# A change to a kernel

A Trainium2 kernel in Tile for eight cores. Each change is traced through the code before it is run; then its result is given, and at the end why.

## The inputs

From the reference program:

~~~python
kernel_name = 'mk_seq_postln_d1_jaxref_r2_a32420'
~~~

The reference program's inputs, by name, type and shape, before any split over the cores:

~~~text
L0_attn_x: bfloat16 [1, 8192, 512]
L0_attn_W_in: bfloat16 [512, 1536]
L0_attn_b_in: bfloat16 [1536]
L0_attn_short_w: bfloat16 [1536, 3]
L0_attn_short_b: bfloat16 [1536]
L0_attn_W1: bfloat16 [3, 64]
L0_attn_b1: bfloat16 [64]
L0_attn_f1: bfloat16 [64]
L0_attn_W2: bfloat16 [64, 64]
L0_attn_b2: bfloat16 [64]
L0_attn_f2: bfloat16 [64]
L0_attn_W3: bfloat16 [64, 512]
L0_attn_b3: bfloat16 [512]
L0_attn_filter_bias: bfloat16 [512]
L0_attn_W_out: bfloat16 [512, 512]
L0_attn_b_out: bfloat16 [512]
L0_ffn_controller: bfloat16 [512, 32, 4]
L0_ffn_f1: bfloat16 [512, 32, 4, 32]
L0_ffn_bias: bfloat16 [32, 4, 32]
L0_ffn_f2: bfloat16 [32, 4, 32, 512]
~~~

## The kernel

This version passes the check below. Lines that stand in the diff are not repeated here, as marked.

~~~python
import math
import numpy as np
import ml_dtypes
from concourse import mybir
import concourse.bass as bass
from concourse.kernels.custom_comms.mesh import tile_mesh_alltoall_device, tile_mesh_allgather_device
L = 8192
N = 2 * L
D = 512
G8 = [list(range(8))]
BF = mybir.dt.bfloat16
F32 = mybir.dt.float32
ACT = mybir.ActivationFunctionType
ALU = mybir.AluOpType
AX = mybir.AxisListType
MAGIC = 12582912.0
def input_shard_spec():
    return {}
def _bf(a):
    return np.ascontiguousarray(a).astype(ml_dtypes.bfloat16)
def _constants():
    n1 = np.arange(64)[:, None]
    k1 = np.arange(64)[None]
    f1 = np.exp(-2j * np.pi * n1 * (k1 + 0.5) / 128)
    F1 = _bf(np.concatenate([f1.real, f1.imag], axis=1))
    n2 = np.arange(128)[:, None, None]
    kk = np.arange(64)[None, :, None]
    k2 = np.arange(128)[None, None]
    g = np.exp(-2j * np.pi * ((n2 * (2 * kk + 1 + 256 * k2)) % (2 * N)) / (2 * N))
    G = _bf(np.stack([g.real, g.imag], axis=2).reshape(128, 64 * 256))
    a = np.arange(128)
    f = np.exp(2j * np.pi * ((a[:, None] * a[None]) % 128) / 128)
    F = _bf(np.concatenate([f.real, f.imag], axis=1))
    k = np.arange(64)[:, None, None]
    t1 = np.arange(128)[None, :, None]
    t2 = np.arange(64)[None, None]
    th = 2 * np.pi * (((t1 + 128 * t2) * (2 * k + 1)) % (2 * N)) / (2 * N)
    H = _bf(np.stack([2.0 / N * np.cos(th), -2.0 / N * np.sin(th)], axis=1).reshape(128, 128 * 64))
    j = (L - 1 - np.arange(L)).astype(np.float32)
    t = (j / np.float32(L - 1)).astype(np.float32)
    ang = (np.float32(2.0 * math.pi) * j / np.float32(L)).astype(np.float32)
    phase = (np.float32(0.0001) * ang).astype(np.float32)
    c = np.cos(phase).astype(np.float32)
    s = (-np.sin(phase)).astype(np.float32)
    def split(v, n):
        out = []
        r = v.astype(np.float32)
        for _ in range(n):
            h = r.astype(ml_dtypes.bfloat16)
            out.append(h)
            r = r - h.astype(np.float32)
        return out
    pe = np.stack(split(t, 3) + split(c, 3) + split(s, 3))
    PE = np.ascontiguousarray(pe.reshape(9, 8, 1024).transpose(1, 0, 2))
    pc = np.zeros((8, 128, 16), np.float32)
    for r in range(8):
        for n in range(8):
            pc[r, :, n] = -t[1024 * r + 128 * n + np.arange(128)]
        pc[r, :, 8] = 0.0 if r == 0 else 1.0
    dmax, dmin = (math.log(0.01) / 0.3, math.log(0.01) / 1.5)
# ... lines 61 to 83 stand in the diff
        cur = [0]
        def at(shape, dt, name, off):
# ... lines 86 to 243 stand in the diff
            nc.tensor.transpose(
                tps[:, 24 + 12 * a : 36 + 12 * a],
                rowW[:].rearrange("m (p a) -> m a p", a=3)[:, a, :],
                ident[0:12, 0:12],
# ... lines 248 to 262 stand in the diff
            for k in range(4):
                nc.tensor.transpose(tp4[:, k, :], xres[:, T, 128 * k : 128 * k + 128], ident)
# ... lines 265 to 301 stand in the diff
                            lhsT=uT[:, m, 128 * n + a : 128 * n + a + 128],
                            rhs=dg[:, 3 * m + a, :],
                            start=False,
                            stop=(ct == 3 and a == 2),
                            skip_group_check=True,
                        )
# ... lines 308 to 405 stand in the diff
                for t in range(8):
                    for q in range(2):
                        t1 = 64 * h + 32 * q + 8 * tb + t
                        nc.tensor.matmul(
                            p[64 * q : 64 * q + 64, t, :], lhsT=C[:, t1, :], rhs=H[:, t1, :], start=True, stop=True
                        )
                dst = Ys[h][:].rearrange("p s (u t) -> p t s u", t=32)[:, 8 * tb : 8 * tb + 8]
                src = p[:].rearrange("p t (s u) -> p t s u", u=8)
                for hh in range(2):
                    tsl = slice(4 * hh, 4 * hh + 4)
                    if hh == 0:
# ... lines 417 to 424 stand in the diff
            nc.vector.bn_stats(st[:], p[:])
            nc.vector.bn_aggr(mv[:], st[:])
            rs = sp.tile([128, 2], F32, name="rs")
            nc.scalar.activation(rs[:, 0:1], mv[:, 1:2], ACT.Sqrt, bias=epst[:])
# ... lines 429 to 446 stand in the diff
                p = ps([128, 512])
                nc.tensor.matmul(p[:], lhsT=ident, rhs=xres[:, T, :], start=True, stop=False)
                nc.tensor.matmul(p[:], lhsT=ones[:], rhs=borow[:], start=False, stop=False)
                for k in range(4):
# ... lines 451 to 467 stand in the diff
                lt[:],
                mx[:].unsqueeze(2).broadcast_to([128, 16, 32]),
                op=ALU.is_equal,
            )
# ... lines 472 to 478 stand in the diff
                banks = [ps([128, 4, 128]) for _ in range(4)]
                for k in range(4):
                    for g in range(4):
                        nc.tensor.matmul(
                            banks[g][:, k, :],
                            lhsT=x1[32 * g : 32 * g + 32, T, 128 * k : 128 * k + 128],
                            rhs=pm[32 * g : 32 * g + 32, t, :],
                            start=True,
                            stop=True,
                            tile_position=(32 * g, 0),
                        )
                for g in range(4):
                    dst = dT[h][:, :, :, 4 * t + g]
                    if g % 2 == 0:
# ... lines 493 to 498 stand in the diff
                    b = 8 * b8 + bb
                    nc.tensor.matmul(
                        p[:, bb], lhsT=fb[:], rhs=ident[0:32, b : b + 1].broadcast_to([32, 64]), start=True, stop=False
                    )
                    for k in range(4):
                        nc.tensor.matmul(
                            p[:, bb],
                            lhsT=f1w[:, k, 128 * b : 128 * b + 128],
                            rhs=dT[h][:, k, 4 * b : 4 * b + 4, :],
                            start=False,
                            stop=k == 3,
                        )
                nc.vector.scalar_tensor_tensor(
# ... lines 512 to 518 stand in the diff
            for c in range(16):
                p = ps([128, 512])
                for bp in range(2):
                    nc.tensor.matmul(
                        p[64 * bp : 64 * bp + 64, :], lhsT=inn[h][:, 2 * c + bp, :], rhs=f2w[:, 2 * c + bp, :], start=True, stop=True
                    )
                st2 = sp.tile([128, 512], BF, name="st2")
                if c % 2 == 0:
                    nc.scalar.copy(st2[:], p[:])
# ... lines 528 to 533 stand in the diff
                for g in range(4):
                    gs = slice(32 * g, 32 * g + 32)
                    nc.tensor.matmul(p[gs, :], lhsT=ident[:, gs], rhs=x1[:, T, :], start=True, stop=False)
                for g in range(4):
                    gs = slice(32 * g, 32 * g + 32)
                    nc.tensor.matmul(
                        p[gs, :],
                        lhsT=pmT[h][:, 128 * t + 32 * g : 128 * t + 32 * g + 32],
                        rhs=int2[h][:, 4 * t + g, :],
                        start=False,
# ... lines 544 to 549 stand in the diff
                og[:, 4 * h : 4 * h + 4, :].rearrange("p t d -> p (t d)"),
                "R p c -> S R p c",
                replica_groups=G8,
            )
            ov = out[0, :, :].rearrange("(r a t h q i) d -> h q a r t i d", r=8, a=2, t=4, h=2, q=2, i=32)
            for t in range(4):
                q, a = t // 2, t % 2
                for r in range(8):
                    (nc.sync if r % 2 == 0 else nc.scalar).dma_start(
# ... lines 559 to 563 stand in the diff
~~~

## The check

Each version is built for the chip and then run in the instruction-level simulator with its race detector on. The run must end, and the outputs must be finite and agree with the reference within bounds. A version can fail by a data race, a semaphore race, a deadlock, NaN or inf, wrong values, a read of memory that it has not written, or a refusal by the build. The simulator fills memory that was never written with NaN and refuses most reads of bytes that still belong to an earlier tile. Tile gives a tile its slot at its first write; tiles of one tag take their slots in the order in which the code first writes them, while other ready work may be reordered; a deadlock over slots is found when the kernel is built. The race detector takes semaphore waits and drains, with what follows from them, as order. Queue order serves between TensorE's matmuls and transposes, except in the row-tile case below; on another engine it does not order a compute instruction's write after an earlier compute instruction's read, whatever the distance. It also counts as data races, when nothing orders them, two engines on one PSUM bank and 32-partition quadrant, reads included; two matmuls from different row tiles of one tiling mode into one bank and quadrant; and two Pool instructions in which different Q7 cores both read or both write the same 16 partitions, the cores being counted from each operand's start partition. A wait on an engine's compute instruction covers its earlier compute instructions. Most reads of SBUF or PSUM bytes last written under another tensor's name are refused, padding included.

## Change 1, to the kernel above

~~~diff
--- before.py
+++ after.py
@@ -61,23 +61,24 @@
     deltas = np.abs(np.linspace(dmax, dmin, D).astype(np.float32)).astype(np.float32)
     DL = np.ascontiguousarray(np.broadcast_to(deltas, (128, D)))
     tie = np.linspace(0.0, 1e-6, 32).astype(np.float32)
-    TIE = np.ascontiguousarray(np.broadcast_to(tie, (128, 32)))
+    TIE = np.broadcast_to(tie, (128, 32))
     ident = np.eye(128)
     bd = (np.arange(128)[:, None] // 32 == (np.arange(64)[None] // 16)).astype(np.float32)
-    IM = _bf(np.concatenate([ident, bd], axis=1))
-    return dict(F1=F1, G=G, F=F, H=H, PE=PE, PC=pc, DL=DL, TIE=TIE, IM=IM)
+    F1p = np.concatenate([F1, np.zeros((64, 128), F1.dtype)], axis=0)
+    CB = np.concatenate([_bf(ident), _bf(bd), F1p, F], axis=1)
+    CF = np.ascontiguousarray(np.concatenate([DL, TIE], axis=1))
+    return dict(CB=CB, CF=CF, G=G, H=H, PE=PE, PC=pc)
 def kernel(tc, ins, outs):
     nc = tc.nc
     out = outs[0]
     cn = {k: nc.inline_tensor(v, "hyc_" + k) for k, v in _constants().items()}
-    i = {k[3:] if False else k: v for k, v in ins.items()}
+    i = ins
     x = i["L0_attn_x"]
     KB = 1024
     with (
         tc.sbuf_pool(name="main", bufs=1) as mp,
         tc.sbuf_pool(name="tmp", bufs=2) as tp,
-        tc.sbuf_pool(name="small", bufs=2) as sp,
-        tc.sbuf_pool(name="sp1", bufs=1) as sp1,
+        tc.sbuf_pool(name="small", bufs=4) as sp,
         tc.psum_pool(name="ps", bufs=8) as pp,
         tc.tile_pool(name="dr", bufs=1, space=bass.MemoryType.DRAM) as dp,
     ):
@@ -86,158 +87,145 @@
             return mp.tile(shape, dt, name=name, offset=int(off))
         def persist(shape, dt, name):
             sz = int(np.prod(shape[1:])) * mybir.dt.size(dt)
-            sz = (sz + 31) // 32 * 32
             t = at(shape, dt, name, cur[0])
-            cur[0] += sz
+            cur[0] += (sz + 31) // 32 * 32
             return t
         def ps(shape, dt=F32):
             return pp.tile(shape, dt, name="ps", tag="ps")
         pid = nc.sync.partition_id()
-        F1 = persist([64, 128], BF, "F1")
-        Fc = persist([128, 256], BF, "Fc")
-        IM = persist([128, 192], BF, "IM")
-        ident = IM[:, 0:128]
-        TIE = persist([128, 32], F32, "TIE")
+        CB = persist([128, 576], BF, "CB")
+        ident = CB[:, 0:128]
+        bdmask = CB[:, 128:192]
+        F1 = CB[0:64, 192:320]
+        Fc = CB[:, 320:576]
+        CF = persist([128, 544], F32, "CF")
+        DL = CF[:, 0:512]
+        TIE = CF[:, 512:544]
         PC = persist([128, 16], F32, "PC")
-        pe = persist([9, 1024], BF, "pe")
         W1e = persist([9, 64], BF, "W1e")
         W2b = persist([64, 64], BF, "W2b")
         W2f = persist([64, 64], F32, "W2f")
         hv = persist([64, 4], BF, "hv")
         hvf = persist([64, 4], F32, "hvf")
-        W3e = persist([65, 512], BF, "W3e")
         rowA = persist([24, 128], BF, "rowA")
         rowW = persist([12, 384], BF, "rowW")
         vec = persist([128, 60], F32, "vec")
-        sbrow = persist([1, 1024], BF, "sbrow")
-        borow = persist([1, 512], BF, "borow")
-        ones = persist([1, 128], BF, "ones")
         fbias = persist([128, 1], BF, "fbias")
         fbiasf = persist([128, 1], F32, "fbiasf")
+        epst = persist([128, 1], F32, "epst")
+        ones = persist([1, 128], BF, "ones")
+        borow = persist([1, 512], BF, "borow")
+        fb = persist([32, 128], BF, "fb")
         ctrl = persist([128, 4, 128], BF, "ctrl")
-        xh = persist([2, 512], BF, "xh")
         xres = persist([128, 8, 512], BF, "xres")
-        x0s = persist([128, 4, 4, 256], BF, "x0s")
         WO = persist([128, 4, 512], BF, "WO")
-        fb = persist([32, 128], BF, "fb")
-        epst = persist([128, 1], F32, "epst")
-        P0 = (cur[0] + 1023) // 1024 * 1024
-        oG = P0
-        oK = oG + 32 * KB
-        o1 = oK + 16 * KB
-        G = at([128, 64, 256], BF, "G", oG)
-        Ks = at([128, 64, 2, 64], BF, "Ks", oK)
-        uT = at([128, 12, 1028], BF, "uT", o1)
-        oxT = o1 + 25 * KB
-        xT = at([128, 4, 1028], BF, "xT", oxT)
-        oW = oxT + 8 * KB + 512
-        Win = at([128, 4, 1536], BF, "Win", oW)
-        odg = oW + 12 * KB
-        dg = at([128, 36, 128], BF, "dg", odg)
-        ovx = odg + 9 * KB
-        kt = at([128, 8, 512], BF, "kt", ovx)
-        oA = ovx + 11 * KB
-        DL = at([128, 512], F32, "DL", oA + 20 * KB)
-        oX = oA + 24 * KB
-        xinK = at([64, 128, 64], BF, "xinK", oX)
-        oEnd = oX + 16 * KB
+        Wx0 = persist([128, 4, 4, 128], BF, "Wx0")
+        dg0 = persist([128, 12, 128], BF, "dg0")
+        rX = cur[0]
+        xT = persist([128, 4, 1028], BF, "xT")
+        cur[0] = (cur[0] + 1023) // 1024 * 1024
+        def region(kb):
+            o = cur[0]
+            cur[0] += int(kb * KB)
+            return o
+        rF = region(32.25)
+        rG = region(32)
+        rK = region(16)
+        rZ = region(32)
+        rA = region(24)
+        rS = region(17)
+        uT = at([128, 8, 1028], BF, "uT", rF)
+        Wvx = at([128, 4, 1024], BF, "Wvx", rF + 16 * KB + 128)
+        dg = at([128, 24, 128], BF, "dg", rF + 24 * KB + 128)
+        sbrow = at([1, 1024], BF, "sbrow", rF + 30 * KB + 128)
+        G = at([128, 64, 256], BF, "G", rG)
+        xinK = at([64, 128, 64], BF, "xinK", rK)
+        xinX = at([64, 128, 64], BF, "xinX", rZ)
+        kt = at([128, 8, 512], BF, "kt", rZ + 16 * KB)
+        vx = at([128, 8, 512], BF, "vx", rZ + 24 * KB)
+        pe = at([9, 1024], BF, "pe", rA + 16 * KB)
+        W3e = at([65, 512], BF, "W3e", rA + 18 * KB)
+        h2 = at([65, 1024], BF, "h2", rA + 20 * KB)
+        xh = at([2, 512], BF, "xh", rA + 22 * KB)
+        Wst = at([128, 4, 512], BF, "Wst", rS)
         ld = nc.sync.dma_start
+        ld2 = nc.scalar.dma_start
+        W1 = i["L0_attn_W1"]
         ld(out=pe[:], in_=cn["PE"][bass.ds(pid, 1), :, :].rearrange("a k t -> (a k) t"))
-        W1 = i["L0_attn_W1"]
-        for r in range(3):
-            ld(out=W1e[3 * r : 3 * r + 3, :], in_=W1[r : r + 1, :].broadcast_to([3, 64]))
-        ld(out=W2b[:], in_=i["L0_attn_W2"][:, :])
+        ld2(out=W1e[:], in_=W1[:, :].unsqueeze(1).broadcast_to([3, 3, 64]))
         for c, nme in enumerate(("b1", "f1", "b2", "f2")):
-            ld(out=hv[:, c : c + 1], in_=i["L0_attn_" + nme][:].rearrange("(p o) -> p o", o=1))
-        ld(out=PC[:], in_=cn["PC"][bass.ds(pid, 1), :, :].rearrange("a p c -> (a p) c"))
-        ld(out=IM[:], in_=cn["IM"][:, :])
+            ld2(out=hv[:, c : c + 1], in_=i["L0_attn_" + nme][:].rearrange("(p o) -> p o", o=1))
+        ld2(out=W2b[:], in_=i["L0_attn_W2"][:, :])
         xv = x[0, bass.ds(pid * 1024, 1024), :].rearrange(
             "(a t h q i) d -> h q a t i d", a=2, t=4, h=2, q=2, i=32
         )
+        ld2(out=CB[:], in_=cn["CB"][:, :])
         for T in range(8):
             h, q, a = T // 4, (T // 2) % 2, T % 2
-            for t in range(4):
-                nc.sync.dma_start(out=xres[32 * t : 32 * t + 32, T, :], in_=xv[h, q, a, t])
+            ld(out=xres[:, T, :], in_=xv[h, q, a])
+        Wv = i["L0_attn_W_in"]
+        pid7 = (pid + 7) % 8
+        ld(out=xh[:], in_=x[0, bass.ds(pid7 * 1024 + 1022, 2), :])
+        for k in range(4):
+            ld(out=Wvx[:, k, :], in_=Wv[128 * k : 128 * k + 128, 512:1536])
+        ld(out=PC[:], in_=cn["PC"][bass.ds(pid, 1), :, :].rearrange("a p c -> (a p) c"))
+        ld(out=CF[:], in_=cn["CF"][:, :])
         ld(out=W3e[0:64, :], in_=i["L0_attn_W3"][:, :])
         ld(out=W3e[64:65, :], in_=i["L0_attn_b3"][:].rearrange("(o d) -> o d", o=1))
-        ld(out=DL[:], in_=cn["DL"][:, :])
-        Wv = i["L0_attn_W_in"]
-        for k in range(4):
-            nc.scalar.dma_start(out=Win[:, k, :], in_=Wv[128 * k : 128 * k + 128, :])
-        Wx0 = at([128, 4, 4, 128], BF, "Wx0", oEnd)
-        for k in range(4):
-            wsrc = Win[:, k, 0:512].rearrange("p (r m j) -> p m r j", r=8, m=4, j=16)
-            for m in range(4):
-                nc.gpsimd.tensor_copy(Wx0[:, k, m, :].rearrange("p (r j) -> p r j", j=16), wsrc[:, m])
-        pid7 = (pid + 7) % 8
-        ld(out=xh[:], in_=x[0, bass.ds(pid7 * 1024 + 1022, 2), :])
-        def chrows(v, dst, r0):
-            ld(out=dst[r0 + 4 : r0 + 12, 0:128], in_=v[512:1536].rearrange("(m p) -> m p", p=128))
-            for k in range(4):
-                ld(
-                    out=dst[r0 + k : r0 + k + 1, 0:128],
-                    in_=v[0:512].rearrange("(o r k j) -> k o r j", o=1, r=8, k=4, j=16)[k],
-                )
-        chrows(i["L0_attn_b_in"], rowA, 0)
-        chrows(i["L0_attn_short_b"], rowA, 12)
+        def chrows(v, r0):
+            ld(out=rowA[r0 + 4 : r0 + 12, :], in_=v[512:1536].rearrange("(m p) -> m p", p=128))
+            ld(out=rowA[r0 : r0 + 4, :], in_=v[0:512].rearrange("(r k j) -> k r j", r=8, k=4, j=16))
+        chrows(i["L0_attn_b_in"], 0)
+        chrows(i["L0_attn_short_b"], 12)
         sw = i["L0_attn_short_w"]
         ld(out=rowW[4:12, :], in_=sw[512:1536, :].rearrange("(m p) a -> m (p a)", p=128))
-        for k in range(4):
-            ld(
-                out=rowW[k : k + 1, :],
-                in_=sw[0:512, :].rearrange("(o r k j) a -> k o r (j a)", o=1, r=8, k=4, j=16)[k],
-            )
+        ld(out=rowW[0:4, :], in_=sw[0:512, :].rearrange("(r k j) a -> k r (j a)", r=8, k=4, j=16))
         ld(out=sbrow[:], in_=i["L0_attn_short_b"][512:1536].rearrange("(o d) -> o d", o=1))
+        for c in range(4):
+            ld(out=G[:, 16 * c : 16 * c + 16, :], in_=cn["G"][:, 4096 * c : 4096 * c + 4096].rearrange("p (k c) -> p k c", c=256))
+        ld(out=Wst[:], in_=Wv[:, 0:512].rearrange("(k p) c -> p k c", p=128))
         ld(out=borow[:], in_=i["L0_attn_b_out"][:].rearrange("(o d) -> o d", o=1))
         fbv = i["L0_attn_filter_bias"][bass.ds(pid * 64, 64)].rearrange("(p o) -> p o", o=1)
         ld(out=fbias[0:64, :], in_=fbv)
         ld(out=fbias[64:128, :], in_=fbv)
-        ld(out=F1[:], in_=cn["F1"][:, :])
-        for c in range(4):
-            ld(out=G[:, 16 * c : 16 * c + 16, :], in_=cn["G"][:, 4096 * c : 4096 * c + 4096].rearrange("p (k c) -> p k c", c=256))
-        ld(out=Fc[:], in_=cn["F"][:, :])
-        wov = i["L0_attn_W_out"][:, :].rearrange("(r k j) o -> r k j o", r=8, k=4, j=16)
-        for r in range(8):
-            for k in range(4):
-                ld(out=WO[16 * r : 16 * r + 16, k, :], in_=wov[r, k])
+        wov = i["L0_attn_W_out"][:, :].rearrange("(r k j) o -> k r j o", r=8, k=4, j=16)
+        for k in range(4):
+            ld(out=WO[:, k, :], in_=wov[k])
         ld(out=ctrl[:], in_=i["L0_ffn_controller"][:, :, :].rearrange("(k p) e s -> p k (e s)", p=128))
-        ld(out=TIE[:], in_=cn["TIE"][:, :])
         ld(out=fb[:], in_=i["L0_ffn_bias"][:, :, :].rearrange("e s f -> e (s f)"))
         nc.vector.memset(ones[:], 1.0)
+        nc.vector.memset(epst[:], 1e-5)
+        nc.vector.memset(h2[64:65, :], 1.0)
         nc.vector.tensor_copy(W2f[:], W2b[:])
         nc.vector.tensor_copy(hvf[:], hv[:])
-        nc.vector.tensor_scalar(hvf[:, 1:2], hvf[:, 1:2], 1.0 / (2 * math.pi), None, op0=ALU.mult)
-        nc.vector.tensor_scalar(hvf[:, 3:4], hvf[:, 3:4], 1.0 / (2 * math.pi), None, op0=ALU.mult)
-        nc.vector.tensor_tensor(hvf[:, 0:1], hvf[:, 0:1], hvf[:, 1:2], op=ALU.mult)
-        nc.vector.tensor_tensor(hvf[:, 2:3], hvf[:, 2:3], hvf[:, 3:4], op=ALU.mult)
-        h2 = at([65, 1024], BF, "h2", oA + 22 * KB)
-        nc.vector.memset(h2[64:65, :], 1.0)
+        nc.vector.tensor_scalar(hvf[:, 1:4:2], hvf[:, 1:4:2], 1.0 / (2 * math.pi), None, op0=ALU.mult)
+        nc.vector.tensor_tensor(hvf[:, 0:4:2], hvf[:, 0:4:2], hvf[:, 1:4:2], op=ALU.mult)
+        def sin_layer(z, col, c, dst):
+            zf = at([64, 512], F32, "zf%d%d" % (c, col), rA + 2 * KB * c)
+            rd = at([64, 512], F32, "rd%d%d" % (c, col), rA + 4 * KB + 2 * KB * c)
+            nc.vector.tensor_scalar(
+                zf[:], z, hvf[:, col + 1 : col + 2], hvf[:, col : col + 1], op0=ALU.mult, op1=ALU.add
+            )
+            nc.vector.tensor_scalar(rd[:], zf[:], MAGIC, -MAGIC, op0=ALU.add, op1=ALU.add)
+            nc.vector.tensor_tensor(zf[:], zf[:], rd[:], op=ALU.subtract)
+            nc.scalar.activation(dst, zf[:], ACT.Sin, scale=6.2831845)
+        h1 = [at([64, 512], F32, "h1%d" % c, rA + 8 * KB + 2 * KB * c) for c in range(2)]
         for c in range(2):
-            cs = slice(512 * c, 512 * c + 512)
-            def sin_layer(z, col, dst):
-                zf = at([64, 512], F32, "zf%d%d" % (c, col), oA + 2 * KB * c + 8 * KB * (col // 2))
-                rd = at([64, 512], F32, "rd%d%d" % (c, col), oA + 4 * KB + 2 * KB * c + 8 * KB * (col // 2))
-                nc.vector.tensor_scalar(
-                    zf[:], z, hvf[:, col + 1 : col + 2], hvf[:, col : col + 1], op0=ALU.mult, op1=ALU.add
-                )
-                nc.vector.tensor_scalar(rd[:], zf[:], MAGIC, -MAGIC, op0=ALU.add, op1=ALU.add)
-                nc.vector.tensor_tensor(zf[:], zf[:], rd[:], op=ALU.subtract)
-                nc.scalar.activation(dst, zf[:], ACT.Sin, scale=6.2831845)
             z1 = ps([64, 512])
-            nc.tensor.matmul(z1[:], lhsT=W1e[:], rhs=pe[:, cs], start=True, stop=True)
-            h1 = at([64, 512], F32, "h1%d" % c, oA + 16 * KB + 2 * KB * c)
-            sin_layer(z1[:], 0, h1[:])
+            nc.tensor.matmul(z1[:], lhsT=W1e[:], rhs=pe[:, 512 * c : 512 * c + 512], start=True, stop=True)
+            sin_layer(z1[:], 0, c, h1[c][:])
+        for c in range(2):
             z2 = ps([64, 512])
-            nc.tensor.matmul(z2[:], lhsT=W2f[:], rhs=h1[:], start=True, stop=True)
-            sin_layer(z2[:], 2, h2[0:64, cs])
+            nc.tensor.matmul(z2[:], lhsT=W2f[:], rhs=h1[c][:], start=True, stop=True)
+            sin_layer(z2[:], 2, c, h2[0:64, 512 * c : 512 * c + 512])
         for n in range(8):
-            dec = at([128, 512], F32, "dec%d" % n, oA + 2 * KB * n)
-            nc.scalar.activation(dec[:], DL[:], ACT.Exp, scale=PC[:, n : n + 1])
+            dec = at([128, 512], F32, "dec%d" % n, rA + 2 * KB * n)
+            nc.scalar.activation(dec[:], DL, ACT.Exp, scale=PC[:, n : n + 1])
             kp = ps([128, 512])
             nc.tensor.matmul(kp[:], lhsT=h2[:, 128 * n : 128 * n + 128], rhs=W3e[:], start=True, stop=True)
             nc.vector.tensor_tensor(kt[:, n, :], kp[:], dec[:], op=ALU.mult)
         A2A = "R p n (S c) -> S (R n) p c"
-        tile_mesh_einops(tc, xinK[:], kt[:], A2A)
+        exchange(tc, xinK[:], kt[:], A2A)
         tps = ps([128, 64], BF)
         nc.tensor.transpose(tps[:, 0:24], rowA[:], ident[0:24, 0:24])
         for a in range(3):
@@ -248,15 +236,18 @@
             )
         nc.vector.tensor_copy(vec[:], tps[:, 0:60])
         nc.vector.tensor_copy(fbiasf[:], fbias[:])
-        for m in range(12):
+        def diag(m, a):
+            return dg0[:, 3 * m + a, :] if m < 4 else dg[:, 3 * (m - 4) + a, :]
+        for m in range(4, 16):
+            m = m % 12
             for a in range(3):
                 nc.gpsimd.tensor_scalar(
-                    dg[:, 3 * m + a, :], ident, vec[:, 24 + 12 * a + m : 25 + 12 * a + m], None, op0=ALU.mult
+                    diag(m, a), ident, vec[:, 24 + 12 * a + m : 25 + 12 * a + m], None, op0=ALU.mult
                 )
         for k in range(4):
-            hp = ps([128, 8], BF)
-            nc.tensor.transpose(hp[:, 0:2], xh[:, 128 * k : 128 * k + 128], ident[0:2, 0:2])
-            nc.vector.tensor_copy(xT[:, k, 0:2], hp[:, 0:2])
+            wsrc = Wst[:, k, :].rearrange("p (r m j) -> p m r j", r=8, m=4, j=16)
+            for m in range(4):
+                nc.gpsimd.tensor_copy(Wx0[:, k, m, :].rearrange("p (r j) -> p r j", j=16), wsrc[:, m])
         for T in range(8):
             h, q, a = T // 4, (T // 2) % 2, T % 2
             tp4 = ps([128, 4, 128], BF)
@@ -265,37 +256,44 @@
             dst = xT[:, :, 2:1026].rearrange("p k (a t h q i) -> p k a t h q i", a=2, t=4, h=2, q=2, i=32)[:, :, a, :, h, q, :]
             src = tp4[:].rearrange("p k (t i) -> p k t i", i=32)
             for k in range(4):
-                eng = nc.vector if k % 2 == 0 else nc.scalar
-                (nc.vector.tensor_copy if k % 2 == 0 else nc.scalar.copy)(dst[:, k], src[:, k])
+                if k < 2:
+                    nc.vector.tensor_copy(dst[:, k], src[:, k])
+                else:
+                    nc.scalar.copy(dst[:, k], src[:, k])
+        hp = ps([128, 4, 2], BF)
+        for k in range(4):
+            nc.tensor.transpose(hp[:, k, :], xh[:, 128 * k : 128 * k + 128], ident[0:2, 0:2])
+        nc.vector.tensor_copy(xT[:, :, 0:2], hp[:])
         def wcols(m, k):
-            if m < 4:
-                return Wx0[:, k, m, :]
-            return Win[:, k, 128 * m : 128 * m + 128]
-        def u_tile(m):
-            for c in range(2):
-                up = ps([128, 512])
+            return Wx0[:, k, m, :] if m < 4 else Wvx[:, k, 128 * (m - 4) : 128 * (m - 4) + 128]
+        def u_chunk(dst, m, c):
+            up = ps([128, 512])
+            for k in range(4):
+                nc.tensor.matmul(
+                    up[:], lhsT=wcols(m, k), rhs=xT[:, k, 2 + 512 * c : 514 + 512 * c], start=k == 0, stop=k == 3
+                )
+            o = dst[:, 2 + 512 * c : 514 + 512 * c]
+            if m % 3 < 2:
+                nc.scalar.activation(o, up[:], ACT.Identity, bias=vec[:, m : m + 1])
+            else:
+                nc.vector.tensor_scalar(o, up[:], vec[:, m : m + 1], None, op0=ALU.add)
+        def u_halo(dst, ms):
+            p = ps([128, 8, 2])
+            for mi, m in enumerate(ms):
                 for k in range(4):
-                    nc.tensor.matmul(
-                        up[:], lhsT=wcols(m, k), rhs=xT[:, k, 2 + 512 * c : 514 + 512 * c], start=k == 0, stop=k == 3
-                    )
-                nc.scalar.activation(uT[:, m, 2 + 512 * c : 514 + 512 * c], up[:], ACT.Identity, bias=vec[:, m : m + 1])
-            hp = ps([128, 8])
-            for k in range(4):
-                nc.tensor.matmul(hp[:, 0:2], lhsT=wcols(m, k), rhs=xT[:, k, 0:2], start=k == 0, stop=k == 3)
-            nc.vector.tensor_scalar(
-                uT[:, m, 0:2], hp[:, 0:2], vec[:, m : m + 1], PC[:, 8:9], op0=ALU.add, op1=ALU.mult
-            )
-        for m in range(4, 12):
-            u_tile(m)
-        vx = at([128, 8, 512], BF, "vx", ovx)
-        for n in range(8):
+                    nc.tensor.matmul(p[:, mi, :], lhsT=wcols(m, k), rhs=xT[:, k, 0:2], start=k == 0, stop=k == 3)
+            for mi, m in enumerate(ms):
+                nc.vector.tensor_scalar(
+                    dst[:, mi, 0:2], p[:, mi, :], vec[:, m : m + 1], PC[:, 8:9], op0=ALU.add, op1=ALU.mult
+                )
+        def conv_vx(n):
             pv = [ps([128, 512]) for _ in range(2)]
             for s in range(2):
                 nc.tensor.matmul(
                     pv[s][:], lhsT=ones[:], rhs=sbrow[:, 512 * s : 512 * s + 512], start=True, stop=False, skip_group_check=True
                 )
                 for ct in range(4):
-                    m = 4 + 4 * s + ct
+                    m = 4 * s + ct
                     for a in range(3):
                         nc.tensor.matmul(
                             pv[s][:, 128 * ct : 128 * ct + 128],
@@ -308,98 +306,107 @@
             x1s = tp.tile([128, 512], BF, name="x1s")
             nc.scalar.copy(x1s[:], pv[0][:])
             nc.vector.tensor_tensor(vx[:, n, :], pv[1][:], x1s[:], op=ALU.mult)
-        def s1(xin, A):
-            for c4 in range(16):
+        u_halo(uT, range(4, 12))
+        for c in range(2):
+            for m in range(4, 12):
+                u_chunk(uT[:, m - 4, :], m, c)
+            for n in range(4 * c, 4 * c + 4):
+                conv_vx(n)
+        sent = exchange(tc, xinX[:], vx[:], A2A)
+        f1w = at([128, 4, 4096], BF, "f1w", rF)
+        f1v = i["L0_ffn_f1"][:, :, :, :].rearrange("(k p) e s f -> p k (e s f)", p=128)
+        for k in range(4):
+            after(tc, ld(out=f1w[:, k, :], in_=f1v[:, k, :]), sent)
+        def s1(xin, A, hc):
+            for c4 in range(8):
                 p = ps([128, 4, 2, 64])
                 for c in range(4):
-                    nc.tensor.matmul(
-                        p[:, c], lhsT=xin[:, :, 4 * c4 + c], rhs=F1[:], start=True, stop=True
-                    )
+                    nc.tensor.matmul(p[:, c], lhsT=xin[:, :, 32 * hc + 4 * c4 + c], rhs=F1, start=True, stop=True)
                 dst = A[:, :, 1:3, 4 * c4 : 4 * c4 + 4].rearrange("p k r c -> p c r k")
                 for r in range(2):
                     if r == 0:
                         nc.scalar.copy(dst[:, :, r], p[:, :, r])
                     else:
                         nc.vector.tensor_copy(dst[:, :, r], p[:, :, r])
-            for k4 in range(4):
-                ksl = slice(16 * k4, 16 * k4 + 16)
+            for k4 in range(2):
+                ksl = slice(32 * k4, 32 * k4 + 32)
                 nc.vector.tensor_scalar(A[:, ksl, 0, :], A[:, ksl, 2, :], -1.0, None, op0=ALU.mult)
-        def s2(A, k4):
-            p = ps([128, 4, 2, 64])
-            for kk in range(4):
-                k = 4 * k4 + kk
+        def s2(A, k8):
+            p = ps([128, 8, 2, 32])
+            for kk in range(8):
+                k = 8 * k8 + kk
                 nc.tensor.matmul(p[:, kk], lhsT=G[:, k, 0:128], rhs=A[:, k, 1:3, :], start=True, stop=False)
                 nc.tensor.matmul(p[:, kk], lhsT=G[:, k, 128:256], rhs=A[:, k, 0:2, :], start=False, stop=True)
             return p
-        AK = at([128, 64, 3, 64], BF, "AK", oA)
-        s1(xinK, AK)
-        for k4 in range(16):
-            p = s2(AK, k4)
-            ksl = slice(4 * k4, 4 * k4 + 4)
-            nc.scalar.copy(Ks[:, ksl, 0:2, :], p[:])
-        xinX = at([64, 128, 64], BF, "xinX", oX)
-        tile_mesh_einops(tc, xinX[:], vx[:], A2A)
-        for m in range(4):
-            u_tile(m)
-        for c in range(2):
-            for m in range(4):
-                p = ps([128, 512])
-                for a in range(3):
-                    nc.tensor.matmul(
-                        p[:], lhsT=dg[:, 3 * m + a, :], rhs=uT[:, m, 512 * c + a : 512 * c + a + 512], start=a == 0, stop=a == 2
-                    )
-                src = p[:].rearrange("p (t b i) -> p b t i", t=4, b=4, i=32)
-                dst = x0s[:, :, m, 128 * c : 128 * c + 128].rearrange("p b (t i) -> p b t i", i=32)
-                nc.scalar.activation(dst, src, ACT.Identity, bias=vec[:, 12 + m : 13 + m])
-        AXt = at([128, 64, 3, 64], BF, "AX", oA)
-        s1(xinX, AXt)
-        ZA = at([128, 64, 2, 64], BF, "ZA", oW)
-        ZB = at([128, 64, 2, 64], BF, "ZB", oW + 16 * KB)
-        for q8 in range(8):
-            Xq = tp.tile([128, 8, 2, 64], BF, name="Xq")
-            for kk in range(2):
-                p = s2(AXt, 2 * q8 + kk)
-                nc.scalar.copy(Xq[:, 4 * kk : 4 * kk + 4], p[:])
-            ksl = slice(8 * q8, 8 * q8 + 8)
-            P1 = tp.tile([128, 8, 2, 64], BF, name="P1")
-            P2 = tp.tile([128, 8, 2, 64], BF, name="P2")
-            for r in range(2):
-                nc.vector.tensor_tensor(P1[:, :, r], Xq[:, :, r], Ks[:, ksl, 0, :], op=ALU.mult)
-                nc.vector.tensor_tensor(P2[:, :, r], Xq[:, :, r], Ks[:, ksl, 1, :], op=ALU.mult)
-            nc.vector.tensor_tensor(ZA[:, ksl, 0, :], P1[:, :, 0], P2[:, :, 1], op=ALU.subtract)
-            nc.vector.tensor_tensor(ZA[:, ksl, 1, :], P1[:, :, 1], P2[:, :, 0], op=ALU.add)
-            nc.vector.tensor_copy(ZB[:, ksl, 1, :], ZA[:, ksl, 0, :])
-            nc.vector.tensor_scalar(ZB[:, ksl, 0, :], ZA[:, ksl, 1, :], -1.0, None, op0=ALU.mult)
-        H = at([128, 128, 64], BF, "H", o1)
-        ld(out=H[:], in_=cn["H"][:, :].rearrange("p (t u) -> p t u", u=64))
-        f2w = at([128, 32, 512], BF, "f2w", oG)
+        AK = [at([128, 64, 3, 32], BF, "AK%d" % hc, rA + 12 * KB * hc) for hc in range(2)]
+        Ks = [at([128, 64, 2, 32], BF, "Ks%d" % hc, rS + 8 * KB * hc) for hc in range(2)]
+        for hc in range(2):
+            s1(xinK, AK[hc], hc)
+        for hc in range(2):
+            for k8 in range(8):
+                p = s2(AK[hc], k8)
+                ksl = slice(8 * k8, 8 * k8 + 8)
+                if k8 % 2 == 0:
+                    nc.scalar.copy(Ks[hc][:, ksl], p[:])
+                else:
+                    nc.vector.tensor_copy(Ks[hc][:, ksl], p[:])
+        H = at([128, 128, 64], BF, "H", rK)
+        after(tc, ld(out=H[:], in_=cn["H"][:, :].rearrange("p (t u) -> p t u", u=64)), sent)
+        AXt = [at([128, 64, 3, 32], BF, "AX%d" % hc, rA + 12 * KB * hc) for hc in range(2)]
+        ZA = [at([128, 64, 2, 32], BF, "ZA%d" % hc, rZ + 16 * KB * hc) for hc in range(2)]
+        ZB = [at([128, 64, 2, 32], BF, "ZB%d" % hc, rZ + 16 * KB * hc + 8 * KB) for hc in range(2)]
+        C = at([128, 128, 64], BF, "C", rA)
+        def mult(hc):
+            for q in range(4):
+                Xq = tp.tile([128, 16, 2, 32], BF, name="Xq")
+                for kk in range(2):
+                    p = s2(AXt[hc], 2 * q + kk)
+                    nc.scalar.copy(Xq[:, 8 * kk : 8 * kk + 8], p[:])
+                ksl = slice(16 * q, 16 * q + 16)
+                K_, za, zb = Ks[hc], ZA[hc], ZB[hc]
+                P1 = tp.tile([128, 16, 2, 32], BF, name="P1")
+                P2 = tp.tile([128, 16, 2, 32], BF, name="P2")
+                for r in range(2):
+                    nc.vector.tensor_tensor(P1[:, :, r], Xq[:, :, r], K_[:, ksl, 0, :], op=ALU.mult)
+                    nc.vector.tensor_tensor(P2[:, :, r], Xq[:, :, r], K_[:, ksl, 1, :], op=ALU.mult)
+                nc.vector.tensor_tensor(za[:, ksl, 0, :], P1[:, :, 0], P2[:, :, 1], op=ALU.subtract)
+                nc.vector.tensor_tensor(za[:, ksl, 1, :], P1[:, :, 1], P2[:, :, 0], op=ALU.add)
+                nc.gpsimd.tensor_copy(zb[:, ksl, 1, :], za[:, ksl, 0, :])
+                nc.gpsimd.tensor_scalar(zb[:, ksl, 0, :], za[:, ksl, 1, :], -1.0, None, op0=ALU.mult)
+        def s3(hc):
+            for c4 in range(8):
+                p = ps([128, 4, 128])
+                for c in range(4):
+                    ch = 4 * c4 + c
+                    for z, f in ((ZA, 0), (ZB, 128)):
+                        nc.tensor.matmul(
+                            p[:, c],
+                            lhsT=z[hc][:, :, :, ch].rearrange("p k r -> p (k r)"),
+                            rhs=Fc[:, f : f + 128],
+                            start=f == 0,
+                            stop=f > 0,
+                        )
+                dst = C[:, :, 32 * hc + 4 * c4 : 32 * hc + 4 * c4 + 4].rearrange("p t c -> p c t")
+                if c4 % 2 == 0:
+                    nc.scalar.copy(dst, p[:])
+                else:
+                    nc.vector.tensor_copy(dst, p[:])
+        for hc in range(2):
+            s1(xinX, AXt[hc], hc)
+        mult(0)
+        mult(1)
+        s3(0)
+        s3(1)
+        f2w = at([128, 32, 512], BF, "f2w", rG)
         f2v = i["L0_ffn_f2"][:, :, :, :].rearrange("(b e) s f d -> (e s f) b d", b=32)
         for k in range(4):
-            nc.sync.dma_start(out=f2w[:, 8 * k : 8 * k + 8, :], in_=f2v[:, 8 * k : 8 * k + 8, :])
-        C = at([128, 128, 64], BF, "C", oA)
-        for c4 in range(16):
-            p = ps([128, 4, 128])
-            for c in range(4):
-                ch = 4 * c4 + c
-                nc.tensor.matmul(
-                    p[:, c], lhsT=ZA[:, :, :, ch].rearrange("p k r -> p (k r)"), rhs=Fc[:, 0:128], start=True, stop=False
-                )
-                nc.tensor.matmul(
-                    p[:, c], lhsT=ZB[:, :, :, ch].rearrange("p k r -> p (k r)"), rhs=Fc[:, 128:256], start=False, stop=True
-                )
-            dst = C[:, :, 4 * c4 : 4 * c4 + 4].rearrange("p t c -> p c t")
-            nc.scalar.copy(dst[:, 0:2], p[:, 0:2])
-            nc.vector.tensor_copy(dst[:, 2:4], p[:, 2:4])
-        f1w = at([128, 4, 4096], BF, "f1w", oW)
-        f1v = i["L0_ffn_f1"][:, :, :, :].rearrange("(k p) e s f -> p k (e s f)", p=128)
-        for k in range(4):
-            nc.sync.dma_start(out=f1w[:, k, :], in_=f1v[:, k, :])
-        yin = [at([128, 8, 256], BF, "yin%d" % h, oX + 8 * KB + 4 * KB * h) for h in range(2)]
-        Ys = [at([128, 8, 256], BF, "Y%d" % h, oX + 4 * KB * h) for h in range(2)]
-        yg = [at([128, 2, 4, 256], BF, "yg%d" % h, o1 + 16 * KB + 4 * KB * h) for h in range(2)]
-        x1 = xres
-        og = xres
-        gdr = [dp.tile([8, 128, 2048], BF, name="gdr%d" % h) for h in range(2)]
+            ld(out=f2w[:, 8 * k : 8 * k + 8, :], in_=f2v[:, 8 * k : 8 * k + 8, :])
+        Ys = [at([128, 8, 256], BF, "Y%d" % h, rZ + 4 * KB * h) for h in range(2)]
+        yin = [at([128, 8, 256], BF, "yin%d" % h, rZ + 8 * KB + 4 * KB * h) for h in range(2)]
+        yg = [at([128, 2, 4, 256], BF, "yg%d" % h, rZ + 16 * KB + 4 * KB * h) for h in range(2)]
+        x1T = [at([128, 4, 512], BF, "x1T%d" % h, rZ + 24 * KB + 4 * KB * h) for h in range(2)]
+        uT0 = at([128, 4, 1028], BF, "uT0", rS)
+        x0s = [at([128, 2, 4, 256], BF, "x0s%d" % h, rS + 8.25 * KB + 4 * KB * h) for h in range(2)]
         for h in range(2):
             for tb in range(4):
                 p = ps([128, 8, 64])
@@ -417,8 +424,27 @@
                         nc.scalar.activation(dst[:, tsl], src[:, tsl], ACT.Identity, bias=fbiasf[:])
                     else:
                         nc.vector.tensor_scalar(dst[:, tsl], src[:, tsl], fbiasf[:], None, op0=ALU.add)
-            tile_mesh_einops(tc, yin[h][:], Ys[h][:], "R (a j) S c -> S (R j) a c", sizes={"j": 16})
-        nc.vector.memset(epst[:], 1e-5)
+            exchange(tc, yin[h][:], Ys[h][:], "R (a j) S c -> S (R j) a c", sizes={"j": 16})
+        u_halo(uT0, range(4))
+        for c in range(2):
+            for m in range(4):
+                u_chunk(uT0[:, m, :], m, c)
+            for m in range(4):
+                p = ps([128, 512])
+                for a in range(3):
+                    nc.tensor.matmul(
+                        p[:], lhsT=diag(m, a), rhs=uT0[:, m, 512 * c + a : 512 * c + a + 512], start=a == 0, stop=a == 2
+                    )
+                src = p[:].rearrange("p (t b q i) -> p b q t i", t=4, b=2, q=2, i=32)
+                for h in range(2):
+                    dst = x0s[h][:, :, m, 128 * c : 128 * c + 128].rearrange("p q (t i) -> p q t i", i=32)
+                    if h == 0:
+                        nc.scalar.activation(dst, src[:, h], ACT.Identity, bias=vec[:, 12 + m : 13 + m])
+                    else:
+                        nc.vector.tensor_scalar(dst, src[:, h], vec[:, 12 + m : 13 + m], None, op0=ALU.add)
+        x1 = xres
+        og = xres
+        gdr = [dp.tile([8, 128, 2048], BF, name="gdr%d" % h) for h in range(2)]
         def layernorm(p, dst):
             st = sp.tile([128, 6], F32, name="st")
             mv = sp.tile([128, 2], F32, name="mv")
@@ -429,18 +455,20 @@
             nc.vector.reciprocal(rs[:, 0:1], rs[:, 0:1])
             nc.vector.tensor_scalar(rs[:, 1:2], mv[:, 0:1], rs[:, 0:1], -1.0, op0=ALU.mult, op1=ALU.mult)
             nc.scalar.activation(dst, p[:], ACT.Identity, scale=rs[:, 0:1], bias=rs[:, 1:2])
-        x1T = [at([128, 4, 512], BF, "x1T%d" % h, o1 + 24 * KB + 4 * KB * h) for h in range(2)]
-        dT = [at([128, 4, 128, 16], BF, "dT%d" % h, (oK, oA)[h]) for h in range(2)]
-        pmT = [at([128, 512], BF, "pmT%d" % h, oEnd + KB * h) for h in range(2)]
-        inn = [at([128, 32, 64], BF, "inn%d" % h, oA + 16 * KB + 4 * KB * h) for h in range(2)]
-        int2 = [at([128, 16, 512], BF, "int2%d" % h, (o1, oX)[h]) for h in range(2)]
-        for h in range(2):
+        dT = [at([128, 4, 128, 16], BF, "dT%d" % h, (rA, rK)[h]) for h in range(2)]
+        inn = [at([128, 32, 64], BF, "inn%d" % h, rA + 16 * KB + 4 * KB * h) for h in range(2)]
+        int2 = [at([128, 16, 512], BF, "int2%d" % h, (rZ, rS)[h]) for h in range(2)]
+        pmT = [at([128, 512], BF, "pmT%d" % h, rX + KB * h) for h in range(2)]
+        pms = [at([128, 4, 128], BF, "pm%d" % h, rX + 2 * KB + KB * h) for h in range(2)]
+        lts = [at([128, 16, 32], F32, "lt%d" % h, rX + 4 * KB + 2 * KB * h) for h in range(2)]
+        def attn_out(h):
             nc.vector.tensor_tensor(
                 yg[h][:].rearrange("p q k t -> p (q k) t"),
                 yin[h][:],
-                x0s[:, 2 * h : 2 * h + 2].rearrange("p q k t -> p (q k) t"),
+                x0s[h][:].rearrange("p q k t -> p (q k) t"),
                 op=ALU.mult,
             )
+            pt = []
             for t in range(4):
                 T = 4 * h + t
                 q, a = t // 2, t % 2
@@ -451,17 +479,22 @@
                     nc.tensor.matmul(
                         p[:], lhsT=yg[h][:, q, k, 128 * a : 128 * a + 128], rhs=WO[:, k, :], start=False, stop=k == 3
                     )
-                layernorm(p, x1[:, T, :])
+                pt.append(p)
+            for t in range(4):
+                layernorm(pt[t], x1[:, 4 * h + t, :])
+            for t in range(4):
+                T = 4 * h + t
                 tq = ps([128, 4, 128], BF)
                 for k in range(4):
                     nc.tensor.transpose(tq[:, k, :], x1[:, T, 128 * k : 128 * k + 128], ident)
                 nc.vector.tensor_copy(x1T[h][:, :, 128 * t : 128 * t + 128], tq[:])
+        def route(h):
             lp = ps([128, 16, 32])
             for k in range(4):
                 nc.tensor.matmul(lp[:], lhsT=ctrl[:, k, :], rhs=x1T[h][:, k, :], start=k == 0, stop=k == 3)
-            lt = sp1.tile([128, 16, 32], F32, name="lt")
-            mx = tp.tile([128, 16], F32, name="mx")
-            nc.vector.tensor_tensor(lt[:], lp[:], TIE[:].unsqueeze(1).broadcast_to([128, 16, 32]), op=ALU.add)
+            lt = lts[h]
+            mx = sp.tile([128, 16], F32, name="mx")
+            nc.vector.tensor_tensor(lt[:], lp[:], TIE.unsqueeze(1).broadcast_to([128, 16, 32]), op=ALU.add)
             nc.vector.tensor_reduce(mx[:], lt[:], axis=AX.X, op=ALU.max)
             nc.vector.tensor_tensor(
                 pmT[h][:].rearrange("p (g i) -> p g i", i=32),
@@ -472,7 +505,7 @@
             pq = ps([128, 4, 128], BF)
             for t in range(4):
                 nc.tensor.transpose(pq[:, t, :], pmT[h][:, 128 * t : 128 * t + 128], ident)
-            pm = at([128, 4, 128], BF, "pm%d" % h, oEnd + 2 * KB + KB * h)
+            pm = pms[h]
             nc.vector.tensor_copy(pm[:], pq[:])
             for t in range(4):
                 T = 4 * h + t
@@ -493,6 +526,7 @@
                         nc.scalar.copy(dst, banks[g][:])
                     else:
                         nc.vector.tensor_copy(dst, banks[g][:])
+        def experts(h):
             for b8 in range(4):
                 p = ps([128, 8, 64])
                 for bb in range(8):
@@ -512,7 +546,7 @@
                     inn[h][:, 8 * b8 : 8 * b8 + 8, :],
                     p[:],
                     0.0,
-                    IM[:, 128:192].unsqueeze(1).broadcast_to([128, 8, 64]),
+                    bdmask.unsqueeze(1).broadcast_to([128, 8, 64]),
                     op0=ALU.max,
                     op1=ALU.mult,
                 )
@@ -528,6 +562,7 @@
                 else:
                     nc.vector.tensor_copy(st2[:], p[:])
                 nc.sync.dma_start(out=int2[h][8 * c : 8 * c + 8, :, :], in_=st2[:])
+        def combine(h):
             for t in range(4):
                 T = 4 * h + t
                 p = ps([128, 512])
@@ -544,6 +579,7 @@
                         stop=True,
                     )
                 layernorm(p, og[:, T, :])
+        def store(h):
             tile_mesh_allgather_device(
                 tc,
                 gdr[h][:],
@@ -559,5 +595,19 @@
                         out=ov[h, q, a, r],
                         in_=gdr[h][r, :, 512 * t : 512 * t + 512].rearrange("(t i) d -> t i d", i=32),
                     )
-def tile_mesh_einops(tc, dst, src, pattern, sizes=None):
-    tile_mesh_alltoall_device(tc, dst, src, pattern, sizes=sizes, replica_groups=G8)
+        for f in (attn_out, route, experts, combine, store):
+            for h in range(2):
+                f(h)
+def exchange(tc, dst, src, pattern, sizes=None):
+    with tc.collective(replica_groups=G8, shared_outs=[dst], sems=1) as cc:
+        (recv,) = cc.sems
+        inc = cc.remote_dma_broadcast_einops(dst, src, remote_sem=recv, rearrange=pattern, sizes=sizes)
+        cc.wait_inc(recv, inc, acquire=[dst])
+        return cc.last_trigger
+def after(tc, inst, trigger):
+    tc.add_manual_dep(
+        inst.ins,
+        trigger.ins.name,
+        mybir.DependencyInfo(mybir.DependencyClass.Sync, mybir.DependencyReason.DATA),
+        reason="keep the weight load behind the exchange",
+    )
~~~

### Trace

1. The diff by hunk.
 - `_constants`: F1, ident, bd and F are packed into `CB` (bf16), DL and TIE into `CF` (fp32).
 - Pools: `small` goes to 4 buffers, `sp1` is dropped.
 - Layout: new persistent tiles, then `rX`, `xT` and regions rF, rG, rK, rZ, rA, rS.
 - Loads: several DMAs merged, some moved to the scalar queue; `Wst` and `Wvx` replace `Win`.
 - Filter MLP: `h1`, `zf`, `rd` move; the two chunks are split by layer.
 - Diagonals: `dg0` (m<4) and `dg` (m 4..11).
 - Short conv: `u_chunk`, `u_halo`, `conv_vx` replace `u_tile`.
 - Spectral part: channels split in halves `hc`; the ZB work moves to Pool.
 - x0 branch: `uT0` and `x0s[h]`, after the y exchanges.
 - Tail: `attn_out`, `route`, `experts`, `combine`, `store`, each run for h=0 and then h=1.
 - Collectives: `exchange` and `after` replace the all-to-all helper.

2. Does it fit? Persistent bytes: CB 1152, CF 2176 (3328), PC 64, W1e 128, W2b 128, W2f 256, hv 32, hvf 32 (3968), rowA 256, rowW 768, vec 256, fbias/fbiasf/epst 96 (5344), ones 256, borow 1024, fb 256, ctrl 1024 (7904), xres 8192, WO 4096, Wx0 4096, dg0 3072 (27360 = rX), xT 8224 (35584), rounded to 35840. Regions 32.25+32+16+32+24+17 = 153.25 KiB = 156928, end 192768. `tmp`: (1024+3·2048)·2 = 14336. `small`: (32·3+64+1024)·4 = 4736. Sum 211840. The Trainium skill's SBUF page gives about 208 KiB usable, 212992. The old layout sums the same way to 212800, so the new one is smaller. Closed.

3. Do parts of one region collide while live?
 - rF: uT 16448 B, Wvx from 16 KiB+128 for 8 KiB, dg 6 KiB to 30 KiB+128, sbrow 2 KiB to 32 KiB+128, inside 32 KiB+256.
 - rZ: xinX 0–16, kt 16–24, vx 24–32.
 - rA early: zf 0–4, rd 4–8, h1 8–12, pe 16, W3e 18, h2 20–22, xh 22–23.
 - rS late: uT0 8224 B, x0s from 8448 to 16640, under 17 KiB.
 - rX: pmT 0–2, pms 2–4, lts 4–8, inside xT's 8224 B.
 None overlap among tiles live together.

4. Is any old tile used after its successor is first written? That could deadlock the build.
 - `dec` follows both sin layers and the z2 matmuls that read h1.
 - AK over dec, pe, h2, xh: `s1(xinK...)` follows the kp matmuls and the `hp` transposes of xh.
 - f1w over uT, Wvx, dg, sbrow: its loads follow the last `conv_vx(7)`. The later x0 branch uses `Wx0` in `u_chunk(uT0...)` and `diag(m<4)`, which is dg0, in its own matmuls, both persistent.
 - AX over AK: after all 16 `s2(AK...)` calls. H over xinK: after `s1(xinK)`.
 - ZA0/ZB0 over xinX: both `s1(xinX...)` calls precede `mult(0)`. ZA1/ZB1 over kt and vx: both exchanges precede them.
 - C over AX: `s3(0)` follows `mult(1)`. This is the tight one, as C covers 16 KiB and reaches into AX1 at 12 KiB; the order `mult(0) mult(1) s3(0)` closes it.
 - Ys, yin, yg and x1T over ZA/ZB: after `s3(1)`. uT0 and x0s over Ks: after `mult`.
 - dT over C and H, inn above 16 KiB: written in `route` and `experts`, after the inverse stage. int2[0] over Ys/yin and int2[1] over uT0/x0s: `attn_out(0)` and `attn_out(1)` both come before any `experts`.
 - pmT, pms and lts over xT: after the last `u_chunk`.

5. Indices of the short conv. `dg[:, 3*m+a]` with m=4*s+ct in 0..7 matches `diag`'s `3*(m-4)+a`. Chunk c=0 writes columns 2..513; n=3, a=2 reads 386..513. n=7, a=2 reads up to 1025, which chunk 1 writes. Columns 0,1 come from `u_halo`, called before. Padding 1026–1027 is never read. `u_halo(uT0, range(4))` reads only p[:,0..3], which were written. Its successive start/stop groups in one bank are closed one after another, and `start` clears bits, not data.

6. Spectral shapes. In `s1`, c4=0..7 with hc gives channels 0..31 and 32..63; dst[:, :, r] is [128,4,64], as is p[:, :, r]. `s2` fills [128,8,2,32] fp32 = 2 KiB, one bank. `mult`: 4 q of 16 k, two s2 each, 64 k in all. In `s3`, `ZA[:, :, :, ch]` has strides 64 and 32, so `(k r)` merges at step 32. The two matmuls start at f=0 and stop at f=128. C is filled at columns 32hc+4c4.. for all 64 channels. The Pool copies touch SBUF only and start at partition 0, so each Q7 core keeps its own partitions.

7. x0 layout. Old b of 4 was 2h+q; new `(t b q i)` with b=h gives the same order. `attn_out` reads `x0s[h]` as (q k) against yin's a=8=(q,k). `hvf[:, 1:4:2]` picks columns 1,3 and `0:4:2` picks 0,2, the same four products as before.

8. Are the merged DMAs misaddressed? The DMA page warns of an SBUF pattern whose later dimension steps partitions. `xres[:, T, :]` is [128,512] with source [4,32,512]; `WO[:, k, :]` takes [8,16,512]. The SBUF side keeps partitions in dim 0, and only the DRAM side is split. The unchanged `int2[h][8 * c : 8 * c + 8, :, :]` from `st2` [128,512] already pairs unequal shapes. W1e receives [3,3,64] with a repeat on the source only, giving rows 0,0,0,1,1,1,2,2,2 as the old loop did. Row order holds elsewhere: wov[k] as (r j) and rowA as k by (r j).

9. PSUM slots: tag `ps` has 8. `attn_out` holds four p, all released by `layernorm` with no later tile needed; `route` holds four `banks`, emptied directly. `layernorm` allocates st, mv, rs per call, with 4 slots each. No cycle. `hp` [128,4,2] bf16 transposes write 4-byte aligned pairs, as the PSUM page requires. The row tiles of `route` still have a bank each.

10. Exchange and `after`. Each exchange opens its own collective with one receive semaphore and waits by `inc`, acquiring dst. f1w and H wait for the trigger of the vx exchange, which needs vx and peers' readiness of xinX. xinX lies where nothing stood before, so no load of H or f1w feeds the trigger, and no cycle shows. The internals of `cc` are not printed, including how the send's read of kt and vx is completed; that stays a residual doubt only.

11. Weighing: no certain fault was found. The riskiest new accesses are the overlays of ZA1/ZB1 on kt/vx and of C on AX. The exchanges issued earlier and the order `mult(1)` before `s3(0)` close them, with Tile's releases. The forecast is a pass, with doubt left on the unprinted collective calls.

Verdict before the run: it passes the check (chance of passing: 78 in 100).

### Result

The version passed the check.

## Why change 1 passed

A near version deadlocked:

~~~text
concourse.bass_interp.DeadlockException: Deadlock detected!
Tile dg_135 (needed by I-286, InstTensorScalarPtr from kernel.py::244) is waiting for a slot of tag 'offset=60544 bytes=6144 bufs=1 align_bytes=32' of pool 'main' (bufs=1); live tiles on the bytes of that tag's free slots: sbrow_136.
Tile f2w_1879 (needed by I-1880, InstDMACopy from kernel.py::403) is waiting for a slot of tag 'offset=68608 bytes=32768 bufs=1 align_bytes=32' of pool 'main' (bufs=1); all of that tag's slots are held by G_137.
[cut]
~~~

From that version to this one:

~~~diff
--- before.py
+++ after.py
@@ -129,5 +129,5 @@
             cur[0] += int(kb * KB)
             return o
-        rF = region(32)
+        rF = region(32.25)
         rG = region(32)
         rK = region(16)
@@ -138,5 +138,5 @@
         Wvx = at([128, 4, 1024], BF, "Wvx", rF + 16 * KB + 128)
         dg = at([128, 24, 128], BF, "dg", rF + 24 * KB + 128)
-        sbrow = at([1, 1024], BF, "sbrow", rF + 30 * KB)
+        sbrow = at([1, 1024], BF, "sbrow", rF + 30 * KB + 128)
         G = at([128, 64, 256], BF, "G", rG)
         xinK = at([64, 128, 64], BF, "xinK", rK)
~~~

The delicate place is the packing of region `rF`. `dg` holds 24·128·2 = 6144 bytes from `rF + 24 * KB + 128`, so it ends at 30 KiB + 128. `sbrow` starts at exactly that byte, `rF + 30 * KB + 128`, and its 2048 bytes end at 32 KiB + 128. `region(32.25)` reaches 32 KiB + 256, so `sbrow` stays clear of `G` too.

The near version put `sbrow` at `rF + 30 * KB`, sharing 128 bytes with `dg`. Its message gives `dg` at offset 60544; less 24704 this is 35840, the `rF` that the layout gives. There `dg` waits on live `sbrow`.

The load of `sbrow` stands first in the code. Its last readers are the bias matmuls in `conv_vx`. The 16 `pv` tiles they open share the eight slots of tag `ps`, and each is freed only after the matmuls with `rhs=dg[:, 3 * m + a, :]` into it. So `sbrow` cannot be released before `dg` is written, and `dg` cannot be written before `sbrow` is released. The rule is the message's: a tile waits while live tiles hold its bytes.

The `f2w` line likely follows from this: `G` stays held because `s2(AXt...)` needs `vx`, hence `dg`. Moving `sbrow` while keeping `region(32)` would have run 128 bytes into `G` (not run).

On a chip. No chip run of this version is shown, and a pass in the simulator leaves that open.

The trace in hindsight. The forecast was right. Step 3 decided it: it places `dg` "to 30 KiB+128" and `sbrow` "to 32 KiB+128, inside 32 KiB+256", the edges on which the near version failed. Step 11 ranked other overlays as riskier, and they held. The byte sums of step 2 recount exactly, and the message's offset confirms its 35840.

Step 10 is false in "waits by `inc`": by default `wait_inc` only declares the count and executes nothing; this core's later accesses to `dst` wait for it. Step 10 also rested on collective internals that are not printed; the pass settles that doubt for the simulator only.

To carry over. When a change packs tiles at hand-written byte offsets, add up each tile's end against the next tile's start, 128-byte shifts included, and ask whether two overlapping tiles must be live at the same time; if so, in code without run-time loops, as here, the build deadlocks.
